# A change to a kernel

A Trainium2 kernel in raw Bass for eight cores. Each change is traced through the code before it is run; then its result is given, and at the end why.

## The inputs

From the reference program:

~~~python
kernel_name = 'mk_seq_preln_d1_jaxref_1024_325dd4'
def setup_inputs(seed: int = 0):
    np.random.seed(seed)
    _w = jnp.asarray
    def _L0_attn_setup():
        import jax, jax.numpy as jnp
        import numpy as np
        DIM = 1024
        HEADS = 16
        GROUPS = 4
        DIM_HEAD = 64
        INNER = HEADS * DIM_HEAD
        KV_DIM = 2 * DIM_HEAD * GROUPS
        B, N = (4, 2048)
        EPS = 1e-06
        def _layernorm(x, scale, bias, eps=EPS):
            mu = jnp.mean(x, axis=-1, keepdims=True)
            var = jnp.mean(jnp.square(x - mu), axis=-1, keepdims=True)
            return (x - mu) * jax.lax.rsqrt(var + eps) * scale + bias
        key = jax.random.key(seed)
        ks = jax.random.split(key, 10)
        lecun = lambda k, shape: jax.random.normal(k, shape, jnp.float32) * (1.0 / np.sqrt(shape[0]))
        return {'x': jax.random.normal(ks[0], (B, N, DIM), jnp.float32), 'ln_scale': jnp.ones((DIM,), jnp.float32), 'ln_bias': jnp.zeros((DIM,), jnp.float32), 'Wq': lecun(ks[1], (DIM, INNER)), 'Wkv': lecun(ks[2], (DIM, KV_DIM)), 'qn_scale': jnp.ones((DIM_HEAD,), jnp.float32), 'qn_bias': jnp.zeros((DIM_HEAD,), jnp.float32), 'kn_scale': jnp.ones((DIM_HEAD,), jnp.float32), 'kn_bias': jnp.zeros((DIM_HEAD,), jnp.float32), 'Wout': lecun(ks[3], (INNER, DIM))}
    _L0_attn_in = _L0_attn_setup()
    def _L0_ffn_setup():
        import jax, jax.numpy as jnp
        import numpy as np
        EMBED_DIM = 1024
        HIDDEN = 4 * EMBED_DIM
        BATCH, SEQ = (4, 4096)
        EPS = 1e-05
        def _quant_weight(w):
            s = jnp.clip(jnp.mean(jnp.abs(w)), EPS, None)
            wq = jnp.clip(jnp.round(w / s), -1.0, 1.0) * s
            return w + jax.lax.stop_gradient(wq - w)
        def _quant_act(x):
            scale = 127.0 / jnp.clip(jnp.max(jnp.abs(x), axis=-1, keepdims=True), EPS, None)
            xq = jnp.clip(jnp.round(x * scale), -128.0, 127.0) / scale
            return x + jax.lax.stop_gradient(xq - x)
        def _bitlinear(x, w):
            return jnp.einsum('bsi,oi->bso', _quant_act(x), _quant_weight(w))
        key = jax.random.key(seed)
        k1, k2, k3 = jax.random.split(key, 3)
        x = jax.random.normal(k1, (BATCH, SEQ, EMBED_DIM), dtype=jnp.float32)
        w1 = jax.random.normal(k2, (HIDDEN, EMBED_DIM), dtype=jnp.float32) * (1.0 / np.sqrt(EMBED_DIM))
        w2 = jax.random.normal(k3, (EMBED_DIM, HIDDEN), dtype=jnp.float32) * (1.0 / np.sqrt(HIDDEN))
        return {'x': x, 'w1': w1, 'w2': w2}
    _L0_ffn_in = _L0_ffn_setup()
    _d = {
        "L0_attn_x": _L0_attn_in["x"],
        "L0_attn_ln_scale": _L0_attn_in["ln_scale"],
        "L0_attn_ln_bias": _L0_attn_in["ln_bias"],
        "L0_attn_Wq": _L0_attn_in["Wq"],
        "L0_attn_Wkv": _L0_attn_in["Wkv"],
        "L0_attn_qn_scale": _L0_attn_in["qn_scale"],
        "L0_attn_qn_bias": _L0_attn_in["qn_bias"],
        "L0_attn_kn_scale": _L0_attn_in["kn_scale"],
        "L0_attn_kn_bias": _L0_attn_in["kn_bias"],
        "L0_attn_Wout": _L0_attn_in["Wout"],
        "L0_ffn_w1": _L0_ffn_in["w1"],
        "L0_ffn_w2": _L0_ffn_in["w2"],
    }
    _x0 = _d["L0_attn_x"]
    _d["L0_attn_x"] = jax.random.normal(jax.random.fold_in(jax.random.key(seed), 1), (16, 2048, 1024), dtype=_x0.dtype)
    del _x0
    return _d
~~~

## The kernel

This version passes the check below. Parts that the changes do not touch are left out, as marked.

~~~python
import numpy as np
import ml_dtypes
from contextlib import ExitStack
import concourse.bass as bass
import concourse.mybir as mybir
from concourse.bass_utils import run_bass_kernel_spmd
from concourse.alu_op_type import AluOpType as OP
F32 = mybir.dt.float32
BF16 = mybir.dt.bfloat16
F16 = mybir.dt.float16
F8 = mybir.dt.float8e4
AF = mybir.ActivationFunctionType
AX = mybir.AxisListType
NSEQ, N, D, NH, NG, DH, HID = 2, 2048, 1024, 16, 4, 64, 4096
NT = NSEQ * N // 128
# ... lines 16 to 23 stand in the diff
        self.order = {e: [] for e in ("pe", "act", "dve", "pool", "sp")}
        self.count = {}
        self.value = {}
        self.bank = {}
        self.due = []
        self.now = 0
    def put(self, engine, kind, *ix):
        name = kind + (str(ix[-1] % SLOTS[kind]) if kind in SLOTS else "")
        self.count[name] = self.count.get(name, 0) + 1
        self.value[(kind, *ix)] = (name, self.count[name] * (16 if kind in DMA else 1))
        self.order[engine].append((kind, *ix))
        if kind in PE_JOBS:
            self.bank[(kind, *ix)] = len(self.bank)
    def at(self, delay, engine, kind, *ix):
        self.due.append((self.now + delay, engine, kind, *ix))
# ... lines 39 to 49 left out
    def need(self, *job):
        if job not in self.value:
            self.flush(until=job)
        assert job in self.value, job
def make_plan():
    pl = Plan()
# ... lines 56 to 62 stand in the diff
        for T in range(4 * b, 4 * b + 4):
# ... lines 64 to 76 stand in the diff
            for t in range(T - 3, T + 1):
                put("dve", "KN", t)
# ... lines 79 to 81 left out
    def q(T, h):
# ... lines 83 to 86 left out
        if h == 1:
# ... lines 88 to 90 left out
            at(2, "dve", "QN", T)
    def qt(T):
# ... lines 93 to 104 stand in the diff
        put("dve", "WOE", T, h)
        if h == 1:
# ... lines 107 to 109 left out
    def yt(T):
# ... lines 111 to 125 left out
    def f2(T, h, k):
# ... lines 127 to 130 left out
        if k == 3:
            put("dve", "F2E", T, h)
# ... lines 133 to 139 stand in the diff
        return [(2.0, f2, T, h, k) for h in (0, 1) for k in range(4)]
    def HT(T):
        return [(0.6, ht, T, j) for j in range(4)]
    def Q(T):
        return [(2.0, q, T, h) for h in (0, 1)]
    def WO(T):
        return [(2.0, wo, T, h) for h in (0, 1)]
    def sg_user(i):
# ... lines 148 to 183 stand in the diff
        if b < 3:
            x_norm(b + 1)
            if b < 2:
# ... lines 187 to 207 stand in the diff
                jobs += [(0.0, x_norm, b)]
                if b < 7:
                    jobs += [(0.0, x_in, b + 1)]
# ... lines 211 to 254 stand in the diff
                i = 128 * p + 2 * k
# ... lines 256 to 272 stand in the diff
                spent += cost
                pos += 1
# ... lines 275 to 280 left out
        self.q, self.plan, self.sems, self.passed = q, plan, sems, {}
    def wait_ge(self, *job):
        name, value = self.plan.value[job]
        if self.passed.get(name, 0) < value:
            self.q.wait_ge(self.sems[name], value)
            self.passed[name] = value
def build_program(detect_races=True):
# ... lines 288 to 290 left out
    pl = make_plan()
    x_in = nc.dram_tensor("x", [NSEQ * N, D], F32, kind="ExternalInput").ap()
    wq_in = nc.dram_tensor("wq", [D, D], F32, kind="ExternalInput").ap()
    wkv_in = nc.dram_tensor("wkv", [D, 512], F32, kind="ExternalInput").ap()
    wout_in = nc.dram_tensor("wout", [D, D], F32, kind="ExternalInput").ap()
    w1t_in = nc.dram_tensor("w1t", [D, HID], F32, kind="ExternalInput").ap()
    w2t_in = nc.dram_tensor("w2t", [HID, D], F32, kind="ExternalInput").ap()
    ln2_in = nc.dram_tensor("ln2", [128, 16], F32, kind="ExternalInput").ap()
    qkn_in = nc.dram_tensor("qkn", [128, 4], F32, kind="ExternalInput").ap()
    qkr_in = nc.dram_tensor("qkr", [128, 256], F32, kind="ExternalInput").ap()
    idb_in = nc.dram_tensor("idb", [128, 128], BF16, kind="ExternalInput").ap()
    idh_in = nc.dram_tensor("idh", [128, 128], F16, kind="ExternalInput").ap()
# ... lines 303 to 316 stand in the diff
    V = sb("V", 2 * 4 * 16 * 65, BF16).rearrange("p (s g k d) -> p s g k d", s=2, g=4, k=16)
    QB = [sb(f"QB{i}", 4096, BF16) for i in range(2)]
# ... lines 319 to 327 stand in the diff
    YB = sb("YB", 1024, F32)
    YQ = YB.bitcast(F16)[:, 0:1024]
    YT = YB.bitcast(BF16)[:, 1024:2048].rearrange("p (c w) -> p c w", w=128)
# ... lines 331 to 342 stand in the diff
    idh = sb("c_idh", 128, F16)
# ... lines 344 to 356 stand in the diff
    bs3 = col("bs3", 12)
    mvx = col("mvx", 2 * NT)
# ... lines 359 to 365 stand in the diff
    ssq = col("ssq", 32)
    rq = col("rq", 32)
# ... lines 368 to 374 left out
    PS = es.enter_context(nc.psum_tensor("PS", [128, 2 * 1024], F32))[:].rearrange("p (k w) -> p k w", w=1024)
# ... lines 376 to 378 left out
    def bank(dt, *job):
        k = pl.bank[job] % 2
        return PA[:, 512 * k:512 * k + 512] if dt == F32 else \
            PA.bitcast(dt)[:, 1024 * k:1024 * k + 1024]
# ... lines 383 to 385 left out
    sems = {name: es.enter_context(nc.semaphore("m_" + name)) for name in pl.count}
# ... lines 387 to 390 left out
    def _(q):
        sp = Queue(q, pl, sems)
        for kind, *ix in pl.order["sp"]:
            if kind == "CONST":
                for dst, src in ((idb, idb_in), (idh, idh_in), (ones, ones_in), (ln2, ln2_in),
                                 (qkn, qkn_in), (qkr, qkr_in)):
# ... lines 397 to 438 stand in the diff
                q.dma_start(out=scr_x[b], in_=HT).then_inc(sems["SPL"], 16)
            elif kind == "LXT":
                b, = ix
                sp.wait_ge("SPL", b)
                if b == 1:
                    sp.wait_ge("KV", 31)
                else:
                    sp.wait_ge("S", 128 * (b - 1) - 1)
                q.dma_start(out=QB[b % 2], in_=scr_x[b]).then_inc(sems["LXT"], 16)
            elif kind == "WQS":
                sp.wait_ge("WQC", 3)
                q.dma_start(out=scr_wq, in_=WR).then_inc(sems["WQS"], 16)
            elif kind == "WOS":
                sp.wait_ge("WOC", 3)
                q.dma_start(out=scr_wo, in_=WOB).then_inc(sems["WOS"], 16)
            elif kind == "WRO":
# ... lines 455 to 465 stand in the diff
                sp.wait_ge("F2E", T, 1)
                q.dma_start(out=y_out[128 * T:128 * T + 128], in_=X2[:, T % 4]).then_inc(sems[f"OUT{T % 4}"], 16)
        for T in range(NT - 4, NT):
            sp.wait_ge("OUT", T)
    @blk.tensor
    def _(q):
        pe = Queue(q, pl, sems)
# ... lines 473 to 477 left out
        q.wait_ge(sems["CONST"], 96)
        for kind, *ix in pl.order["pe"]:
# ... lines 480 to 519 left out
                ins.then_inc(sems["XT"], 1)
# ... lines 521 to 531 left out
                ins.then_inc(sems["KV"], 1)
            elif kind == "KT":
# ... lines 534 to 537 left out
                for pr in (0, 1):
                    for t in range(4):
                        ins = q.transpose(out=o[:, 512 * pr + 128 * t:512 * pr + 128 * t + 128],
                                          in_=KH[:, t, 128 * pr:128 * pr + 128], identity=idb)
                ins.then_inc(sems["KT"], 1)
            elif kind == "Q":
                T, h = ix
                p, t = divmod(T, 4)
                free("Q", T, h)
                if p == 0:
# ... lines 548 to 557 stand in the diff
                                   rhs=WRc[:, c, 512 * h:512 * h + 512], start=(c == 0), stop=(c == 7))
                ins.then_inc(sems["Q"], 1)
            elif kind == "QT":
                T, = ix
                free("QT", T)
                pe.wait_ge("QN", T)
                o = bank(BF16, "QT", T)
                for c in range(8):
                    ins = q.transpose(out=o[:, 128 * c:128 * c + 128], in_=QH[:, T % 2, 128 * c:128 * c + 128],
                                      identity=idb)
                ins.then_inc(sems["QT"], 1)
# ... lines 569 to 588 stand in the diff
                T, = ix
                free("YT", T)
                pe.wait_ge("YQ", T)
                o = bank(F16, "YT", T)
                for c in range(8):
                    ins = q.transpose(out=o[:, 128 * c:128 * c + 128], in_=YQ[:, 128 * c:128 * c + 128],
                                      identity=idh)
                ins.then_inc(sems["YT"], 1)
# ... lines 597 to 605 left out
                ins.then_inc(sems["F1"], 1)
# ... lines 607 to 614 left out
                ins.then_inc(sems["HT"], 1)
            elif kind in ("F2", "F2+"):
                T, h, k = (*ix, 0) if kind == "F2" else ix
                if k == 0:
                    free("F2", T, h)
                    pe.wait_ge("HTE", T, 3)
                    pe.wait_ge("WT", 1, 15)
                o = bank(F32, "F2", T, h)
                for c in range(8 * k, 8 * k + 8):
                    ins = q.matmul(out=o, lhsT=HTc[:, c], rhs=W2[:, c, 512 * h:512 * h + 512],
                                   start=(c == 0), stop=(c == 31))
                if k == 3:
                    ins.then_inc(sems["F2"], 1)
            elif kind == "WS":
# ... lines 629 to 634 stand in the diff
    @blk.scalar
    def _(q):
        act = Queue(q, pl, sems)
        seq = [0]
        def then(ins):
            ins.then_inc(aseq, 1)
            seq[0] += 1
            q.wait_ge(aseq, seq[0])
        for kind, *ix in pl.order["act"]:
# ... lines 644 to 662 left out
            elif kind == "RX":
                b, = ix
                act.wait_ge("BN", 4 * b + 3)
                v = mvx[:, 8 * b:8 * b + 8].rearrange("p (t k) -> p t k", k=2)[:, :, 1]
# ... lines 667 to 672 stand in the diff
                act.wait_ge("KV", T)
                if T >= 4:
                    act.wait_ge("KN", T - 4)
                act.wait_ge("ONES", 0)
# ... lines 677 to 679 left out
                q.activation(out=KR[:, T % 4], in_=o[:, 0:256], func=AF.Copy).then_inc(sems["KVE"], 1)
# ... lines 681 to 687 left out
            elif kind == "RQ":
# ... lines 689 to 691 left out
                then(q.activation(out=o, in_=ssq[:, 16 * (T % 2):16 * (T % 2) + 16], func=AF.Ln,
                                  bias=cst[:, 1:2], scale=1.0 / 64))
                q.activation(out=o, in_=o, func=AF.Exp, scale=-0.5).then_inc(sems["RQ"], 1)
            elif kind == "R3":
# ... lines 696 to 698 left out
                then(q.activation(out=o, in_=mv3[:, 2 * T + 1:2 * T + 2], func=AF.Ln, bias=cst[:, 2:3]))
                q.activation(out=o, in_=o, func=AF.Exp, scale=-0.5).then_inc(sems["R3"], 1)
# ... lines 701 to 713 stand in the diff
        pool = Queue(q, pl, sems)
        for kind, *ix in pl.order["pool"]:
            if kind == "ONES":
                q.memset(wsum, 0.0)
# ... lines 718 to 730 stand in the diff
                if T >= 1:
                    pool.wait_ge("QRD", T - 1)
                q.tensor_tensor(out=XQ, in0=XS[:, T % 2], in1=XS[:, T % 2],
                                op=OP.mult).then_inc(sems["QSQ"], 1)
    @blk.vector
    def _(q):
        dve = Queue(q, pl, sems)
        seq = [0]
        def then(ins):
            ins.then_inc(vseq, 1)
            seq[0] += 1
            q.wait_ge(vseq, seq[0])
        q.wait_ge(sems["CONST"], 96)
        for kind, *ix in pl.order["dve"]:
            if kind == "NRM":
                u, = ix
# ... lines 747 to 753 stand in the diff
                dn = den[:, 8 * (u % 2):8 * (u % 2) + 8].rearrange("p (r t) -> p r t", t=4)
                then(q.reciprocal(out=dn, in_=acc[:, :, :, 64]))
                for r in (0, 1):
                    ins = q.tensor_tensor(out=AO[:, :, 128 * c + 64 * r:128 * c + 64 * r + 64],
                                          in0=acc[:, r, :, 0:64],
                                          in1=dn[:, r].unsqueeze(2).broadcast_to([128, 4, 64]), op=OP.mult)
                ins.then_inc(sems["NRM"], 1)
# ... lines 761 to 772 left out
            elif kind == "BNE":
# ... lines 774 to 777 left out
                then(q.scalar_tensor_tensor(out=gsum[:, 0:1], in0=gsum[:, 0:1], scalar=8.0, in1=gsum[:, 3:4],
                                            op0=OP.mult, op1=OP.add))
                q.tensor_scalar(out=nbnd, in0=gsum[:, 0:1], scalar1=-0.125 * 1.02, scalar2=-0.5,
# ... lines 781 to 792 stand in the diff
                b, t = divmod(T, 4)
                dve.wait_ge("RX", b)
# ... lines 795 to 801 stand in the diff
                dve.wait_ge("XT", b, j)
                if j == 0 and b >= 2:
                    dve.wait_ge("SPL", b - 1)
                    dve.wait_ge("KV", 4 * b - 1)
                o = bank(BF16, "XT", b, j)
                xn = QBc[0] if b == 0 else HTx
                for k in (0, 1):
                    c = 2 * j + k
# ... lines 810 to 815 stand in the diff
                k = T // 4 % 2 * 16 + T % 4 * 4
                q.tensor_reduce(out=ssk[:, k:k + 4], in_=KS[:, T % 2].rearrange("p (g d) -> p g d", d=64),
                                axis=AX.X, op=OP.add).then_inc(sems["KRD"], 1)
# ... lines 819 to 832 left out
            elif kind == "KTE":
# ... lines 834 to 836 left out
                q.tensor_scalar(out=K[:, s, :, 512 * k:512 * k + 512],
                                in0=bank(BF16, "KT", b).rearrange("p (g n) -> p g n", g=2),
                                scalar1=qkn[:, 2:3], scalar2=qkn[:, 3:4], op0=OP.mult,
                                op1=OP.add).then_inc(sems["KTE"], 1)
            elif kind == "QE":
                T, h = ix
# ... lines 843 to 850 stand in the diff
                T, = ix
                dve.wait_ge("QSQ", T)
                q.tensor_reduce(out=ssq[:, 16 * (T % 2):16 * (T % 2) + 16],
                                in_=XQ.rearrange("p (g d) -> p g d", d=64),
                                axis=AX.X, op=OP.add).then_inc(sems["QRD"], 1)
# ... lines 856 to 865 left out
                                op=OP.mult).then_inc(sems["QN"], 1)
            elif kind == "QTE":
# ... lines 868 to 870 left out
                if p == 0 and t == 0:
                    dve.wait_ge("KV", 3)
                q.tensor_scalar(out=QBc[p % 2][:, :, 128 * t:128 * t + 128],
                                in0=bank(BF16, "QT", T).rearrange("p (c w) -> p c w", w=128),
                                scalar1=qkn[:, 0:1], scalar2=qkn[:, 1:2], op0=OP.mult,
                                op1=OP.add).then_inc(sems["QTE"], 1)
# ... lines 877 to 891 stand in the diff
                T, = ix
# ... lines 893 to 932 left out
                q.tensor_scalar(out=H[:, 512 * n:512 * n + 512], in0=bank(F32, "F1", T, n), scalar1=c1[:, T:T + 1],
                                scalar2=None, op0=OP.mult).then_inc(sems["F1E"], 1)
# ... lines 935 to 950 left out
                                op1=OP.add).then_inc(sems["HQ"], 1)
# ... lines 952 to 958 left out
                q.tensor_scalar(out=HT[:, 1024 * j:1024 * j + 1024], in0=bank(F16, "HT", T, j), scalar1=-RND,
                                scalar2=None, op0=OP.add).then_inc(sems["HTE"], 1)
            elif kind == "F2E":
                T, h = ix
                dve.wait_ge("F2", T, h)
                dve.wait_ge("HQ", T)
                q.scalar_tensor_tensor(out=X2[:, T % 4, 512 * h:512 * h + 512], in0=bank(F32, "F2", T, h),
                                       scalar=c2[:, T:T + 1], in1=X2[:, T % 4, 512 * h:512 * h + 512],
                                       op0=OP.mult, op1=OP.add).then_inc(sems["F2E"], 1)
            elif kind == "WKC":
                i, = ix
# ... lines 970 to 976 stand in the diff
                                          axis=AX.X, op=OP.add)
                then(ins)
                then(q.tensor_scalar(out=wmean, in0=wmean, scalar1=1.0 / 64, scalar2=None, op0=OP.mult))
                for c in range(4):
                    q.tensor_tensor(out=WKV[:, 4 * i + c, 0:256].rearrange("p (g d) -> p g d", d=64),
                                    in0=w[:, c, 0:256].rearrange("p (g d) -> p g d", d=64),
# ... lines 983 to 999 stand in the diff
                r = wred[:, 16 * m:16 * m + 16]
                then(q.tensor_reduce(out=r[:, 0:1], in_=bank(F32, "WS", m)[:, 0:16], axis=AX.X, op=OP.add))
                then(q.tensor_scalar(out=r[:, 1:2], in0=r[:, 0:1], scalar1=1.0 / (D * HID), scalar2=1e-5,
                                     op0=OP.mult, op1=OP.max))
                q.tensor_scalar(out=r[:, 2:3], in0=r[:, 1:2], scalar1=1.0 / 127, scalar2=None, op0=OP.mult)
# ... lines 1005 to 1017 stand in the diff
                                     op0=OP.is_lt, saturate=False))
                q.scalar_tensor_tensor(out=dst, in0=src, scalar=wred[:, 16 * m + 3:16 * m + 4], in1=dst,
                                       op0=OP.is_gt, op1=OP.subtract, saturate=False).then_inc(sems["WT"], 1)
# ... lines 1021 to 1039 left out
        ln2=np.ascontiguousarray(np.concatenate(
            [np.asarray(L["L0_attn_ln_scale"], np.float32).reshape(8, 128).T,
             np.asarray(L["L0_attn_ln_bias"], np.float32).reshape(8, 128).T], axis=1)),
        qkn=np.ascontiguousarray(np.stack([np.tile(a, 2) for a in norms], axis=1)),
        qkr=np.ascontiguousarray(np.tile(np.concatenate(norms)[None], (128, 1))),
# ... lines 1045 to 1062 left out
~~~

## The check

Each version is built for the chip and then run in the instruction-level simulator with its race detector on. The run must end, and the outputs must be finite and agree with the reference within bounds. A version can fail by a data race, a semaphore race, a deadlock, NaN or inf, wrong values, a read of memory that it has not written, or a refusal by the build. The simulator fills memory that was never written with NaN and refuses most reads of bytes that still belong to an earlier tile.

## Change 1, to the kernel above

~~~diff
--- before.py
+++ after.py
@@ -16,8 +16,8 @@
 NB = NSEQ * N // 512
 RND = 1536.0
 TABLES = "natural_log_exp_and_others"
-SLOTS = {"SG": 2, "LX": 4, "OUT": 4}
-DMA = ("CONST", "SG", "LX", "OUT", "SPL", "LXT", "WRO", "WRQ", "WQS", "WOS")
+SLOTS = {"SG": 6, "SH": 4, "LK": 8, "LX": 4, "LAO": 2, "OUT": 4}
+DMA = ("CONST", "SG", "SH", "LK", "LX", "LAO", "AOS", "OUT", "SPL", "LXT", "WRO", "WRQ", "WQS", "WOS")
 PE_JOBS = ("XT", "KV", "KT", "Q", "QT", "AT", "WO", "YT", "F1", "HT", "F2", "WS")
 class Plan:
     def __init__(self):
@@ -56,7 +56,7 @@
     put, at = pl.put, pl.at
     def x_in(b):
         for T in range(4 * b, 4 * b + 4):
-            put("sp", "LX", T)
+            put("sp", "LK", T)
             put("dve", "BN", T)
         put("act", "RX", b)
     def x_norm(b):
@@ -64,13 +64,13 @@
             put("dve", "XN", T)
     def xt(b, j):
         put("pe", "XT", b, j)
-        put("dve", "XTE", b, j)
+        put("act" if b < 4 else "dve", "XTE", b, j)
         if j == 3 and b > 0:
             put("sp", "SPL", b)
     def kv(T):
         put("pe", "KV", T)
         put("act", "KVE", T)
-        put("pool", "KSQ", T)
+        put("dve", "KSQ", T)
         put("dve", "KRD", T)
         if T % 4 == 3:
             put("act", "RK", T // 4)
@@ -93,12 +93,13 @@
         pl.need("QN", T)
         put("pe", "QT", T)
         put("dve", "QTE", T)
+    def lao(T):
+        put("sp", "LAO", T)
     def at_(T):
-        pl.need("NRM", 8 * (T // 4) + 7)
         put("pe", "AT", T)
         put("dve", "ATE", T)
     def wo(T, h):
-        pl.need("LX", 32 + T)
+        pl.need("LX", T)
         if T and h == 0:
             pl.need("YQ", T - 1)
         put("pe", "WO", T, h)
@@ -133,7 +134,7 @@
             if h == 1:
                 put("sp", "OUT", T)
                 if T + 4 < NT:
-                    at(1, "sp", "LX", 36 + T)
+                    at(1, "sp", "LX", T + 4)
     def F1(T):
         return [(2.0, f1, T, n) for n in range(8)]
     def F2(T):
@@ -148,36 +149,48 @@
         if i < 2:
             return ("dve", "WKC", i)
         if i < 6:
-            return ("dve", "WQC", i - 2)
+            return ("pool", "WQC", i - 2)
         if i < 10:
             return ("act", "WOC", i - 6)
-        m, r = divmod(i - 10, 32)
-        return ("act", "WA", m, r) if r < 16 else ("dve", "WT", m, r - 16)
+        if i < 42:
+            return ("act" if i % 2 else "dve", "WA" if i % 2 else "WD", (i - 10) // 16, (i - 10) % 16)
+        return ("dve", "WT", 0, i - 42)
     def weights(i):
-        job = sg_user(i)
-        put(*job)
-        if job[1] == "WQC" and job[2] == 3:
-            put("sp", "WQS", 0)
-        if job[1] == "WOC" and job[2] == 3:
-            put("sp", "WOS", 0)
-        if job[1] == "WA" and job[3] == 15:
-            put("pe", "WS", job[2])
-            put("dve", "WSE", job[2])
-        if i + 2 < 74:
-            put("sp", "SG", i + 2)
+        if i < 58:
+            job = sg_user(i)
+            if job[1] == "WQC":
+                put("dve", "WQM", job[2])
+            put(*job)
+            if job[1] == "WQC" and job[2] == 3:
+                put("sp", "WQS", 0)
+            if job[1] == "WOC" and job[2] == 3:
+                put("sp", "WOS", 0)
+            if i in (25, 41):
+                put("pe", "WS", job[2])
+                put("dve", "WSE", job[2])
+            if i + 6 < 58:
+                put("sp", "SG", i + 6)
+            if i >= 54:
+                put("sp", "SH", i - 54)
+        else:
+            r = i - 58
+            put("dve", "WT", 1, r)
+            if r + 4 < 16:
+                put("sp", "SH", r + 4)
     put("sp", "CONST", 0)
-    put("sp", "SG", 0)
-    put("sp", "SG", 1)
     put("pool", "ONES", 0)
     put("dve", "BND", 0)
     put("act", "BNA", 0)
     put("dve", "BNE", 0)
     x_in(0)
+    put("sp", "SG", 0)
+    put("sp", "SG", 1)
     weights(0)
     weights(1)
     x_norm(0)
     x_in(1)
-    weights(2)
+    for i in range(2, 6):
+        put("sp", "SG", i)
     for b in range(4):
         for j in range(4):
             xt(b, j)
@@ -187,21 +200,21 @@
                 x_in(b + 2)
         for T in range(4 * b, 4 * b + 4):
             kv(T)
-        weights(3 + 2 * b)
+        weights(2 + b)
         kt(b)
-        if b < 3:
-            weights(4 + 2 * b)
     for T in range(4):
         for h in (0, 1):
             q(T, h)
         if T > 1:
             qt(T - 2)
+        for i in range(3):
+            weights(6 + 3 * T + i)
     qt(2)
     qt(3)
     x_in(4)
-    stream = 10
+    stream = 18
     tail = []
-    for p in range(NB + 1):
+    for p in range(NB + 2):
         jobs = []
         if p == 0:
             for b in range(4, 8):
@@ -211,44 +224,47 @@
                 jobs += [(0.6, xt, b, j) for j in range(4)]
                 jobs += [(2.0, kv, T) for T in range(4 * b, 4 * b + 4)]
                 jobs += [(0.6, kt, b)]
+        A = 4 * (p + 1)
+        if p < 2:
+            jobs += [(0.0, put, "sp", "LXT", p + 1)]
+            jobs += Q(A) + Q(A + 1) + [(0.6, qt, A)] + Q(A + 2) + [(0.6, qt, A + 1)] + Q(A + 3)
+            jobs += [(0.6, qt, A + 2), (0.6, qt, A + 3)]
+            if p == 1:
+                jobs += [(0.0, put, "sp", "WRO", 2), (0.0, lao, 0), (0.0, lao, 1)]
+                jobs += [(0.0, put, "sp", "LX", t) for t in range(4)]
         else:
-            T = 4 * (p - 1)
-            jobs += tail[:4] + [(0.6, at_, T)] + WO(T) + [(0.6, at_, T + t) for t in (1, 2, 3)]
-            jobs += [(0.6, yt, T)] + WO(T + 1) + F1(T) + tail[4:]
-            jobs += [(0.6, yt, T + 1)] + WO(T + 2) + F1(T + 1) + HT(T) + F2(T)
+            T = 4 * (p - 2)
+            jobs += tail[:4] + [(0.6, at_, T), (0.0, lao, T + 2)] + WO(T) + [(0.6, at_, T + 1), (0.0, lao, T + 3)]
+            jobs += [(0.6, yt, T)] + WO(T + 1) + F1(T) + tail[4:] + [(0.6, at_, T + 2)]
+            jobs += [(0.6, yt, T + 1)] + WO(T + 2) + F1(T + 1) + HT(T) + F2(T) + [(0.6, at_, T + 3)]
             jobs += [(0.6, yt, T + 2)] + WO(T + 3)
             if p < NB - 1:
-                jobs += [(0.0, put, "sp", "WRQ", p + 1), (0.0, put, "sp", "LXT", p + 1)]
+                jobs += [(0.0, put, "sp", "WRQ", p), (0.0, put, "sp", "LXT", p + 1)]
             jobs += F1(T + 2) + HT(T + 1) + F2(T + 1) + [(0.6, yt, T + 3)]
             if p < NB - 1:
-                A = T + 8
                 jobs += Q(A) + Q(A + 1) + Q(A + 2) + [(0.6, qt, A)] + Q(A + 3) + [(0.6, qt, A + 1)]
                 jobs += [(0.0, put, "sp", "WRO", p + 1)]
             jobs += F1(T + 3) + HT(T + 2) + F2(T + 2)
             if p < NB - 1:
                 jobs += [(0.6, qt, A + 2), (0.6, qt, A + 3)]
+            if p <= NB:
+                jobs += [(0.0, lao, T + 4), (0.0, lao, T + 5)]
             jobs += HT(T + 3)
             tail = F2(T + 3)
-            if p == NB:
+            if p == NB + 1:
                 jobs += tail
-        if p == 0:
-            jobs += [(0.0, put, "sp", "LXT", 1)]
-            jobs += Q(4) + Q(5) + Q(6) + [(0.6, qt, 4)] + Q(7) + [(0.6, qt, t) for t in (5, 6, 7)]
-            jobs += [(0.0, put, "sp", "WRO", 1)]
-            jobs += [(0.0, put, "sp", "LX", 32 + t) for t in range(4)]
         total = sum(j[0] for j in jobs)
         pos, spent, granted = 0, 0.0, 0.0
         bonus = 5.0
-        base = (total - (4 * bonus if 0 < p < NB else 0)) / 64
+        base = (total - (4 * bonus if 1 < p < NB else 0)) / 64
         for k in range(64):
             pl.now += 1
             gelu = any(d[2] == "GEL" and d[0] <= pl.now for d in pl.due)
             pl.flush()
-            if p == 0:
-                if stream < 74:
-                    weights(stream)
-                    stream += 1
-            granted += base + (bonus if gelu and p < NB else 0.0)
+            if p < 2 and k % 2 == 0 and stream < 74:
+                weights(stream)
+                stream += 1
+            granted += base + (bonus if gelu and 1 < p < NB else 0.0)
             mid = (spent + granted) / 2
             last = k == 63
             if p < NB:
@@ -256,17 +272,19 @@
                 for kt2 in (i, i + 1):
                     put("pe", "S", kt2)
                     put("act", "EXP", kt2)
-            while pos < len(jobs) and spent + jobs[pos][0] / 2 < mid and not (k == 0 and jobs[pos][1] == at_):
+            while pos < len(jobs) and spent + jobs[pos][0] / 2 < mid:
                 cost, fn, *args = jobs[pos]
                 fn(*args)
                 spent += cost
                 pos += 1
-            if p < NB or k == 0:
+            if p < NB or (p == NB and k == 0):
                 for kt2 in (128 * p + 2 * k - 2, 128 * p + 2 * k - 1):
                     if kt2 >= 0:
                         put("pe", "PV", kt2)
                         if kt2 % 16 == 15:
                             put("dve", "NRM", kt2 // 16)
+                        if kt2 % 128 == 127:
+                            put("sp", "AOS", kt2 // 128)
             while pos < len(jobs) and (last or spent + jobs[pos][0] / 2 < granted):
                 cost, fn, *args = jobs[pos]
                 fn(*args)
@@ -303,14 +321,16 @@
     ones_in = nc.dram_tensor("ones", [128, 128], F32, kind="ExternalInput").ap()
     y_out = nc.dram_tensor("y", [NSEQ * N, D], F32, kind="ExternalOutput").ap()
     scr_x = nc.dram_tensor("scr_x", [NB, 128, 4096], BF16).ap()
+    scr_ao = nc.dram_tensor("scr_ao", [NB, 128, 4096], BF16).ap()
     scr_wq = nc.dram_tensor("scr_wq", [128, 8192], BF16).ap()
     scr_wo = nc.dram_tensor("scr_wo", [128, 8192], BF16).ap()
     def sb(name, width, dt):
         return es.enter_context(nc.sbuf_tensor(name, [128, width], dt))[:]
-    W1 = sb("W1", 8 * HID, F8).rearrange("p (c w) -> p c w", w=HID)
+    W1f = sb("W1", 8 * HID, F8)
+    W1 = W1f.rearrange("p (c w) -> p c w", w=HID)
+    WOB = W1f.bitcast(BF16)[:, 8192:16384]
     W2f = sb("W2", 32 * D, F8)
     W2 = W2f.rearrange("p (c w) -> p c w", w=D)
-    WOB = W2f.bitcast(BF16)[:, 0:8192]
     WR = sb("WR", 8192, BF16)
     WRc = WR.rearrange("p (c w) -> p c w", w=D)
     K = sb("K", 2 * 2 * N, BF16).rearrange("p (s g n) -> p s g n", s=2, g=2)
@@ -319,9 +339,12 @@
     QBc = [a.rearrange("p (c w) -> p c w", w=512) for a in QB]
     WKV = QBc[1]
     P = sb("P", 4 * 1024, BF16).rearrange("p (k w) -> p k w", w=1024)
-    AO = sb("AO", 4 * 1024, BF16).rearrange("p (t w) -> p t w", w=1024)
+    AOf = sb("AO", 4 * 1024, BF16)
+    AO = AOf.rearrange("p (t w) -> p t w", w=1024)
     XS = sb("XS", 2 * 1024, F32).rearrange("p (k w) -> p k w", w=1024)
-    AOT = XS.rearrange("p k w -> p (k w)").bitcast(BF16).rearrange("p (t c w) -> p t c w", t=4, c=8)
+    XSb = XS.rearrange("p k w -> p (k w)").bitcast(BF16)
+    AOL = XSb[:, 0:2048].rearrange("p (k w) -> p k w", w=1024)
+    AOT = XSb[:, 2048:4096].rearrange("p (k c w) -> p k c w", k=2, c=8)
     XQ = sb("XQ", 1024, F32)
     X2 = sb("X2", 4 * 1024, F32).rearrange("p (k w) -> p k w", w=1024)
     XC = sb("XC", 1024, F32)
@@ -331,12 +354,15 @@
     KR = YB.rearrange("p (k w) -> p k w", w=256)
     KS = XC.rearrange("p (k w) -> p k w", w=256)
     H = sb("H", HID, F32)
-    SG = H.rearrange("p (k w) -> p k w", w=2048)
     HQ = sb("HQ", HID, F16)
     XN = HQ.bitcast(BF16).rearrange("p (t w) -> p t w", w=1024)
     HT = sb("HT", HID, BF16)
     HTc = HT.rearrange("p (c w) -> p c w", w=128)
     HTx = HT.rearrange("p (c w) -> p c w", w=512)
+    SG = [W2f.bitcast(F32)[:, 2048 * k:2048 * k + 2048] for k in range(4)] + \
+        [H[:, 2048 * k:2048 * k + 2048] for k in range(2)]
+    SH = [SG[4], SG[5], HQ.bitcast(F32), HT.bitcast(F32)]
+    XK = [X2[:, k] for k in range(4)] + [W1f.bitcast(F32)[:, 1024 * k:1024 * k + 1024] for k in range(4)]
     QH = sb("QH", 2 * 1024, BF16).rearrange("p (k w) -> p k w", w=1024)
     KH = QH[:, 0].rearrange("p (t w) -> p t w", w=256)
     idb = sb("c_idb", 128, BF16)
@@ -344,13 +370,13 @@
     ones = sb("c_ones", 128, F32)
     ln2 = sb("c_ln2", 16, F32)
     qkn = sb("c_qkn", 4, F32)
-    qkr = sb("c_qkr", 256, F32)
+    qkr = AOf.bitcast(F32)[:, 0:256]
     cols = {}
     def col(name, width):
         cols[name] = sb("s_" + name, width, F32)
         return cols[name]
     cst = col("cst", 3)
-    gtmp = col("gtmp", 256)
+    gtmp = AOf.bitcast(F32)[:, 256:512]
     gsum = col("gsum", 8)
     nbnd = col("nbnd", 1)
     bst = col("bst", 24).rearrange("p (k w) -> p k w", w=12)
@@ -359,7 +385,7 @@
     rx = col("rx", NT)
     wsum = col("wsum", 32)
     wmean = col("wmean", 16)
-    gmean = col("gmean", 32)
+    gmean = col("gmean", 128)
     wred = col("wred", 32)
     ssk = col("ssk", 32)
     rk = col("rk", 32)
@@ -397,42 +423,69 @@
                     q.dma_start(out=dst, in_=src).then_inc(sems["CONST"], 16)
             elif kind == "SG":
                 i, = ix
-                slot = SG[:, i % 2]
+                slot = SG[i % 6]
+                if 6 <= i < 8:
+                    sp.wait_ge("WKC", i - 6)
+                elif 8 <= i < 12:
+                    sp.wait_ge("WQC", i - 8)
+                elif 12 <= i < 16:
+                    sp.wait_ge("WOC", i - 12)
+                elif 16 <= i < 48:
+                    sp.wait_ge("WA" if i % 2 else "WD", (i - 16) // 16, (i - 16) % 16)
+                elif i >= 48:
+                    sp.wait_ge("WT", 0, i - 48)
                 if i < 2:
                     q.dma_start(out=slot.rearrange("p (c w) -> p c w", w=512),
                                 in_=wkv_in[512 * i:512 * i + 512].rearrange("(c p) w -> p c w", p=128)
-                                ).then_inc(sems[f"SG{i % 2}"], 16)
-                    continue
-                if i < 4:
-                    sp.wait_ge("WKC", i - 2)
-                elif i < 8:
-                    sp.wait_ge("WQC", i - 4)
-                elif i < 12:
-                    sp.wait_ge("WOC", i - 8)
-                elif (i - 12) % 32 < 16:
-                    sp.wait_ge("WA", (i - 12) // 32, (i - 12) % 32)
-                else:
-                    sp.wait_ge("WT", (i - 12) // 32, (i - 12) % 32 - 16)
-                if i < 10:
-                    w_in, r = (wq_in, i - 2) if i < 6 else (wout_in, i - 6)
-                else:
-                    w_in, r = (w1t_in, (i - 10) % 16) if i < 42 else (w2t_in, (i - 42) % 16)
-                if 10 <= i < 42:
-                    q.dma_start(out=slot, in_=w_in[128 * (r // 2):128 * (r // 2) + 128,
-                                                   2048 * (r % 2):2048 * (r % 2) + 2048]
-                                ).then_inc(sems[f"SG{i % 2}"], 16)
-                else:
+                                ).then_inc(sems[f"SG{i % 6}"], 16)
+                elif i < 10 or 26 <= i < 42:
+                    w_in, r = (wq_in, i - 2) if i < 6 else (wout_in, i - 6) if i < 10 else (w2t_in, i - 26)
                     q.dma_start(out=slot.rearrange("p (c w) -> p c w", w=1024),
                                 in_=w_in[256 * r:256 * r + 256].rearrange("(c p) w -> p c w", p=128)
-                                ).then_inc(sems[f"SG{i % 2}"], 16)
+                                ).then_inc(sems[f"SG{i % 6}"], 16)
+                else:
+                    r = (i - 10) % 16
+                    q.dma_start(out=slot, in_=w1t_in[128 * (r // 2):128 * (r // 2) + 128,
+                                                     2048 * (r % 2):2048 * (r % 2) + 2048]
+                                ).then_inc(sems[f"SG{i % 6}"], 16)
+            elif kind == "SH":
+                r, = ix
+                if r >= 4:
+                    sp.wait_ge("WT", 1, r - 4)
+                elif r < 2:
+                    sp.wait_ge("WT", 0, (10, 11)[r])
+                elif r == 2:
+                    sp.wait_ge("XT", 7, 3)
+                else:
+                    sp.wait_ge("SPL", 7)
+                    sp.wait_ge("KV", 31)
+                q.dma_start(out=SH[r % 4].rearrange("p (c w) -> p c w", w=1024),
+                            in_=w2t_in[256 * r:256 * r + 256].rearrange("(c p) w -> p c w", p=128)
+                            ).then_inc(sems[f"SH{r % 4}"], 16)
+            elif kind == "LK":
+                T, = ix
+                if T >= 8:
+                    sp.wait_ge("XN", T - 8)
+                q.dma_start(out=XK[T % 8], in_=x_in[128 * T:128 * T + 128]).then_inc(sems[f"LK{T % 8}"], 16)
             elif kind == "LX":
-                j, = ix
-                if j >= 36:
-                    sp.wait_ge("OUT", j - 36)
-                elif j >= 4:
-                    sp.wait_ge("XN", j - 4)
-                T = j % 32
-                q.dma_start(out=X2[:, j % 4], in_=x_in[128 * T:128 * T + 128]).then_inc(sems[f"LX{j % 4}"], 16)
+                T, = ix
+                if T >= 4:
+                    sp.wait_ge("OUT", T - 4)
+                else:
+                    sp.wait_ge("XN", 31)
+                q.dma_start(out=X2[:, T % 4], in_=x_in[128 * T:128 * T + 128]).then_inc(sems[f"LX{T % 4}"], 16)
+            elif kind == "AOS":
+                p, = ix
+                sp.wait_ge("NRM", 8 * p + 7)
+                q.dma_start(out=scr_ao[p], in_=AOf).then_inc(sems["AOS"], 16)
+            elif kind == "LAO":
+                T, = ix
+                sp.wait_ge("AOS", T // 4)
+                sp.wait_ge("QN", min(4 * (T // 4) + 11, NT - 1))
+                if T >= 2:
+                    sp.wait_ge("AT", T - 2)
+                q.dma_start(out=AOL[:, T % 2], in_=scr_ao[T // 4, :, 1024 * (T % 4):1024 * (T % 4) + 1024]
+                            ).then_inc(sems[f"LAO{T % 2}"], 16)
             elif kind == "SPL":
                 b, = ix
                 sp.wait_ge("XTE", b, 3)
@@ -455,11 +508,11 @@
                 p, = ix
                 sp.wait_ge("WOS", 0)
                 sp.wait_ge("WQS", 0)
-                sp.wait_ge("Q", min(4 * p + 3, NT - 1), 1)
+                sp.wait_ge("Q", 4 * p + 3, 1)
                 q.dma_start(out=WR, in_=scr_wo).then_inc(sems["WRO"], 16)
             elif kind == "WRQ":
                 p, = ix
-                sp.wait_ge("WO", 4 * (p - 1) - 1, 1)
+                sp.wait_ge("WO", 4 * p - 5, 1)
                 q.dma_start(out=WR, in_=scr_wq).then_inc(sems["WRQ"], 16)
             elif kind == "OUT":
                 T, = ix
@@ -548,10 +601,10 @@
                     pe.wait_ge("XTE", 0, 3)
                 else:
                     pe.wait_ge("LXT", p)
-                if p < 2:
+                if p < 3:
                     pe.wait_ge("WQC", 3)
                 else:
-                    pe.wait_ge("WRQ", p)
+                    pe.wait_ge("WRQ", p - 1)
                 o = bank(F32, "Q", T, h)
                 for c in range(8):
                     ins = q.matmul(out=o, lhsT=QBc[p % 2][:, c, 128 * t:128 * t + 128],
@@ -569,20 +622,20 @@
             elif kind == "AT":
                 T, = ix
                 free("AT", T)
-                pe.wait_ge("NRM", 8 * (T // 4) + 7)
+                pe.wait_ge("LAO", T)
                 o = bank(BF16, "AT", T)
                 for c in range(8):
-                    ins = q.transpose(out=o[:, 128 * c:128 * c + 128], in_=AO[:, T % 4, 128 * c:128 * c + 128],
+                    ins = q.transpose(out=o[:, 128 * c:128 * c + 128], in_=AOL[:, T % 2, 128 * c:128 * c + 128],
                                       identity=idb)
                 ins.then_inc(sems["AT"], 1)
             elif kind == "WO":
                 T, h = ix
                 free("WO", T, h)
                 pe.wait_ge("ATE", T)
-                pe.wait_ge("WRO", min(T // 4 + 1, NB - 1))
+                pe.wait_ge("WRO", min(T // 4 + 2, NB - 1))
                 o = bank(F32, "WO", T, h)
                 for c in range(8):
-                    ins = q.matmul(out=o, lhsT=AOT[:, T % 4, c], rhs=WRc[:, c, 512 * h:512 * h + 512],
+                    ins = q.matmul(out=o, lhsT=AOT[:, T % 2, c], rhs=WRc[:, c, 512 * h:512 * h + 512],
                                    start=(c == 0), stop=(c == 7))
                 ins.then_inc(sems["WO"], 1)
             elif kind == "YT":
@@ -629,6 +682,7 @@
                 m, = ix
                 free("WS", m)
                 pe.wait_ge("WA", m, 15)
+                pe.wait_ge("WD", m, 14)
                 o = bank(F32, "WS", m)
                 q.matmul(out=o[:, 0:16], lhsT=ones, rhs=wsum[:, 16 * m:16 * m + 16],
                          start=True, stop=True).then_inc(sems["WS"], 1)
@@ -667,6 +721,19 @@
                 o = rx[:, 4 * b:4 * b + 4]
                 then(q.activation(out=o, in_=v, func=AF.Ln, bias=cst[:, 0:1], scale=float(1.0 + 1e-6)))
                 q.activation(out=o, in_=o, func=AF.Exp, scale=-0.5).then_inc(sems["RX"], 1)
+            elif kind == "XTE":
+                b, j = ix
+                act.wait_ge("XT", b, j)
+                if j == 0 and b >= 2:
+                    act.wait_ge("SPL", b - 1)
+                    act.wait_ge("KV", 4 * b - 1)
+                o = bank(BF16, "XT", b, j)
+                xn = QBc[0] if b == 0 else HTx
+                for k in (0, 1):
+                    c = 2 * j + k
+                    ins = q.activation(out=xn[:, c], in_=o[:, 512 * k:512 * k + 512], func=AF.Identity,
+                                       bias=ln2[:, 8 + c:9 + c], scale=ln2[:, c:c + 1])
+                ins.then_inc(sems["XTE"], 1)
             elif kind == "KVE":
                 T, = ix
                 s, kt = divmod(T, 16)
@@ -701,13 +768,14 @@
             elif kind == "WOC":
                 i, = ix
                 act.wait_ge("SG", 6 + i)
-                q.activation(out=WOB[:, 2048 * i:2048 * i + 2048], in_=SG[:, i % 2],
+                q.activation(out=WOB[:, 2048 * i:2048 * i + 2048], in_=SG[i],
                              func=AF.Copy).then_inc(sems["WOC"], 1)
             elif kind == "WA":
                 m, r = ix
-                act.wait_ge("SG", 10 + 32 * m + r)
+                act.wait_ge("SG", 10 + 16 * m + r)
                 act.wait_ge("ONES", 0)
-                q.activation(out=SG[:, r % 2], in_=SG[:, r % 2], func=AF.Abs,
+                w = SG[(10 + 16 * m + r) % 6]
+                q.activation(out=w, in_=w, func=AF.Abs,
                              accum_out=wsum[:, 16 * m + r:16 * m + r + 1]).then_inc(sems["WA"], 1)
     @blk.gpsimd
     def _(q):
@@ -718,13 +786,13 @@
                 for k, v in enumerate((1e-11, 1e-6, 1e-5)):
                     q.memset(cst[:, k:k + 1], v)
                 q.memset(V.rearrange("p s g k d -> p (s g k) d")[:, :, 64:65], 1.0).then_inc(sems["ONES"], 1)
-            elif kind == "KSQ":
-                T, = ix
-                pool.wait_ge("KVE", T)
-                if T >= 2:
-                    pool.wait_ge("KRD", T - 2)
-                q.tensor_tensor(out=KS[:, T % 2], in0=KR[:, T % 4], in1=KR[:, T % 4],
-                                op=OP.mult).then_inc(sems["KSQ"], 1)
+            elif kind == "WQC":
+                i, = ix
+                pool.wait_ge("WQM", i)
+                q.tensor_tensor(out=WR[:, 2048 * i:2048 * i + 2048].rearrange("p (g d) -> p g d", d=64),
+                                in0=SG[2 + i].rearrange("p (g d) -> p g d", d=64),
+                                in1=gmean[:, 32 * i:32 * i + 32].unsqueeze(2).broadcast_to([128, 32, 64]),
+                                op=OP.subtract).then_inc(sems["WQC"], 1)
             elif kind == "QSQ":
                 T, = ix
                 pool.wait_ge("QE", T, 1)
@@ -747,7 +815,7 @@
                 p, c = divmod(u, 8)
                 dve.wait_ge("PV", 16 * u + 15)
                 if c == 0 and p:
-                    dve.wait_ge("AT", 4 * p - 1)
+                    dve.wait_ge("AOS", p - 1)
                 if u >= 2:
                     dve.wait_ge("NRM", u - 2)
                 acc = PVr[:, :, 0:260].rearrange("p r (t d) -> p r t d", d=65)
@@ -781,12 +849,12 @@
                                 op0=OP.mult, op1=OP.add).then_inc(sems["BNE"], 1)
             elif kind == "BN":
                 T, = ix
-                dve.wait_ge("LX", T)
+                dve.wait_ge("LK", T)
                 if T >= 2:
                     dve.wait_ge("BN", T - 2)
                 st = bst[:, T % 2]
-                q.bn_stats(out=st[:, 0:6], in_=X2[:, T % 4, 0:512])
-                then(q.bn_stats(out=st[:, 6:12], in_=X2[:, T % 4, 512:1024]))
+                q.bn_stats(out=st[:, 0:6], in_=XK[T % 8][:, 0:512])
+                then(q.bn_stats(out=st[:, 6:12], in_=XK[T % 8][:, 512:1024]))
                 q.bn_aggr(out=mvx[:, 2 * T:2 * T + 2], in_=st).then_inc(sems["BN"], 1)
             elif kind == "XN":
                 T, = ix
@@ -795,7 +863,7 @@
                 dve.wait_ge("BN", T)
                 if b:
                     dve.wait_ge("XT", b - 1, 3)
-                q.tensor_scalar(out=XN[:, t], in0=X2[:, T % 4], scalar1=mvx[:, 2 * T:2 * T + 1],
+                q.tensor_scalar(out=XN[:, t], in0=XK[T % 8], scalar1=mvx[:, 2 * T:2 * T + 1],
                                 scalar2=rx[:, T:T + 1], op0=OP.subtract, op1=OP.mult).then_inc(sems["XN"], 1)
             elif kind == "XTE":
                 b, j = ix
@@ -810,6 +878,13 @@
                     ins = q.tensor_scalar(out=xn[:, c], in0=o[:, 512 * k:512 * k + 512], scalar1=ln2[:, c:c + 1],
                                           scalar2=ln2[:, 8 + c:9 + c], op0=OP.mult, op1=OP.add)
                 ins.then_inc(sems["XTE"], 1)
+            elif kind == "KSQ":
+                T, = ix
+                dve.wait_ge("KVE", T)
+                if T >= 2:
+                    dve.wait_ge("KRD", T - 2)
+                q.tensor_tensor(out=KS[:, T % 2], in0=KR[:, T % 4], in1=KR[:, T % 4],
+                                op=OP.mult).then_inc(sems["KSQ"], 1)
             elif kind == "KRD":
                 T, = ix
                 dve.wait_ge("KSQ", T)
@@ -843,8 +918,8 @@
                 dve.wait_ge("Q", T, h)
                 if T >= 2:
                     dve.wait_ge("QN", T - 2)
-                if T >= 8:
-                    dve.wait_ge("WO", 4 * (T // 4) - 5, 1)
+                if T >= 12:
+                    dve.wait_ge("WO", 4 * (T // 4) - 9, 1)
                 q.tensor_copy(out=XS[:, T % 2, 512 * h:512 * h + 512],
                               in_=bank(F32, "Q", T, h)).then_inc(sems["QE"], 1)
             elif kind == "QRD":
@@ -877,15 +952,15 @@
             elif kind == "ATE":
                 T, = ix
                 dve.wait_ge("AT", T)
-                dve.wait_ge("QN", min(4 * (T // 4) + 7, NT - 1))
-                if T >= 4:
-                    dve.wait_ge("WO", T - 4, 1)
-                q.tensor_copy(out=AOT[:, T % 4], in_=bank(BF16, "AT", T).rearrange("p (c w) -> p c w", w=128)
+                dve.wait_ge("QN", min(4 * (T // 4) + 11, NT - 1))
+                if T >= 2:
+                    dve.wait_ge("WO", T - 2, 1)
+                q.tensor_copy(out=AOT[:, T % 2], in_=bank(BF16, "AT", T).rearrange("p (c w) -> p c w", w=128)
                               ).then_inc(sems["ATE"], 1)
             elif kind == "WOE":
                 T, h = ix
                 dve.wait_ge("WO", T, h)
-                dve.wait_ge("LX", 32 + T)
+                dve.wait_ge("LX", T)
                 q.tensor_tensor(out=X2[:, T % 4, 512 * h:512 * h + 512], in0=bank(F32, "WO", T, h),
                                 in1=X2[:, T % 4, 512 * h:512 * h + 512], op=OP.add).then_inc(sems["WOE"], 1)
             elif kind == "BN3":
@@ -970,7 +1045,7 @@
                 dve.wait_ge("SG", i)
                 if i:
                     dve.wait_ge("WKC", i - 1)
-                w = SG[:, i % 2].rearrange("p (c w) -> p c w", w=512)
+                w = SG[i].rearrange("p (c w) -> p c w", w=512)
                 for c in range(4):
                     ins = q.tensor_reduce(out=wmean[:, 4 * c:4 * c + 4],
                                           in_=w[:, c, 0:256].rearrange("p (g d) -> p g d", d=64),
@@ -983,17 +1058,12 @@
                                     in1=wmean[:, 4 * c:4 * c + 4].unsqueeze(2).broadcast_to([128, 4, 64]),
                                     op=OP.subtract)
                 q.tensor_copy(out=WKV[:, 4 * i:4 * i + 4, 256:512], in_=w[:, :, 256:512]).then_inc(sems["WKC"], 1)
-            elif kind == "WQC":
+            elif kind == "WQM":
                 i, = ix
                 dve.wait_ge("SG", 2 + i)
-                if i:
-                    dve.wait_ge("WQC", i - 1)
-                w = SG[:, i % 2].rearrange("p (g d) -> p g d", d=64)
-                then(q.tensor_reduce(out=gmean, in_=w, axis=AX.X, op=OP.add))
-                then(q.tensor_scalar(out=gmean, in0=gmean, scalar1=1.0 / 64, scalar2=None, op0=OP.mult))
-                q.tensor_tensor(out=WR[:, 2048 * i:2048 * i + 2048].rearrange("p (g d) -> p g d", d=64), in0=w,
-                                in1=gmean.unsqueeze(2).broadcast_to([128, 32, 64]),
-                                op=OP.subtract).then_inc(sems["WQC"], 1)
+                m = gmean[:, 32 * i:32 * i + 32]
+                then(q.tensor_reduce(out=m, in_=SG[2 + i].rearrange("p (g d) -> p g d", d=64), axis=AX.X, op=OP.add))
+                q.tensor_scalar(out=m, in0=m, scalar1=1.0 / 64, scalar2=None, op0=OP.mult).then_inc(sems["WQM"], 1)
             elif kind == "WSE":
                 m, = ix
                 dve.wait_ge("WS", m)
@@ -1005,13 +1075,24 @@
                 q.tensor_scalar(out=r[:, 3:4], in0=r[:, 1:2], scalar1=0.5, scalar2=None, op0=OP.mult)
                 q.tensor_scalar(out=r[:, 4:5], in0=r[:, 1:2], scalar1=-0.5, scalar2=None,
                                 op0=OP.mult).then_inc(sems["WSE"], 1)
+            elif kind == "WD":
+                m, r = ix
+                dve.wait_ge("SG", 10 + 16 * m + r)
+                dve.wait_ge("ONES", 0)
+                q.tensor_reduce(out=wsum[:, 16 * m + r:16 * m + r + 1], in_=SG[(10 + 16 * m + r) % 6], axis=AX.X,
+                                op=OP.add, apply_absolute_value=True).then_inc(sems["WD"], 1)
             elif kind == "WT":
                 m, r = ix
-                dve.wait_ge("SG", 26 + 32 * m + r)
                 dve.wait_ge("WSE", m)
-                if m == 1:
+                if m == 0:
+                    dve.wait_ge("SG", 42 + r)
                     dve.wait_ge("WOS", 0)
-                src = SG[:, r % 2]
+                    dve.wait_ge("XN", 31)
+                    src = SG[r % 6]
+                else:
+                    dve.wait_ge("SH", r)
+                    dve.wait_ge("WT", 0, 15)
+                    src = SH[r % 4]
                 dst = W1[:, r // 2, 2048 * (r % 2):2048 * (r % 2) + 2048] if m == 0 else \
                     W2f[:, 2048 * r:2048 * r + 2048]
                 then(q.tensor_scalar(out=dst, in0=src, scalar1=wred[:, 16 * m + 4:16 * m + 5], scalar2=None,
~~~

### Trace

1. Hunks in order.
   - SLOTS/DMA: SG gets 6 slots; SH 4, LK 8, LAO 2; AOS is new.
   - Plan: `x_in` uses LK. XTE goes to ACT for b<4. KSQ moves from Pool to DVE. `lao` is added. WQC goes to Pool, with WQM on DVE. The abs sums split into WA (odd) and WD (even). WT 1 is fed by SH.
   - Attention output is consumed two blocks later, through `scr_ao`; the loop runs NB+2 = 10 passes.
   - Buffers: WOB in the upper half of W1f, SG 0-3 in W2f, SG 4-5 in H. SH uses H, HQ and HT; XK uses X2 and the lower half of W1f. AOL/AOT are the halves of XS. qkr and gtmp sit in AO; gmean grows to 128.
   - SP, PE, ACT, Pool and DVE bodies follow these names.

2. Sizes. W2f is 32768 bytes, which is 4 slots of 8192. H is 16384, two slots; HQ and HT are 8192 each. XK 4-7 take W1f bytes 0-16383, and WOB is bf16 8192:16384, bytes 16384-32767, so they are disjoint. XS is 8192 bytes: AOL is exactly `XS[:, 0]` and AOT exactly `XS[:, 1]`. Two 1024-byte columns go and gmean adds 384, so SBUF shrinks.

3. Startup on SP: CONST, LK 0-3, SG 0, SG 1, SG 6, SG 7, LK 4-7, SG 2-5. Does SG 6 ahead of SG 2 block? It waits WKC 0, which needs only SG 0. DVE order is BND, BNE, BN 0-3, WKC 0, WKC 1, so it proceeds. The semaphore of slot 0 counts SG 0 then SG 6, as `count` does.

4. SG reuse: the user of slot i%6 is i-6.
   - i=6 waits WKC 0, i=8 WQC 0, i=12 WOC 0.
   - i=16 is even and waits WD 0,0, the user of 10. i=31 waits WA 0,15, the user of 25. i=47 waits WA 1,15. i=48 waits WT 0,0 and i=57 WT 0,9.
   - Sources: 26-41 give w2t r=0-15, and 42 gives w1t r=0. Both match their users.
   - WQC on Pool reads SG without its own wait, but `pool.wait_ge("WQM", i)` follows DVE's SG wait. Its operands are all in SBUF, legal for GpSimd. Each WQM has its own 32 columns of gmean.

5. Sums: WA covers odd r, WD even r. WS waits `WA m,15` and `WD m,14`, so all 16 columns of `wsum` are written. Both wait ONES, which zeroes them. WS is emitted at i=25 (m=0) and i=41 (m=1), where those jobs exist.

6. WT and SH.
   - WT 0,r overwrites XK and WOB. It waits `WOS` and `XN 31`. Can XN 31 stand behind WT 0,0 in DVE order? Pass 0 issues stream items at even k from 18, so i=42 comes at k=48. `x_norm(7)` follows 33 units of jobs out of 62.4, granted 0.975 per k, hence about k=34. It is earlier; no cycle.
   - Pass 1 covers 50-73 by k=46, before F1 starts in pass 2.
   - SH 0 and 1 wait WT 0,10 and 11, the last users of slots 4 and 5. SH 2 waits XT 7,3, the last reader of XN in HQ. SH 3 waits SPL 7 and KV 31, the readers of HT. SH 4 waits WT 1,0.
   - WT 1 writes W2f only after WT 0,15, when slots 0-3 are read out.

7. X loads. LK 8 waits XN 0, and XN waits BN, so both readers are covered. LK 20 in pass 0 waits XN 12, emitted earlier. LX 0-3 wait XN 31; LX T≥4 waits OUT T-4. `wo` asks for LX T, put in pass 1 or by `at`, and `need` flushes it.

8. XTE now has two incrementing engines: ACT for values 1-16, DVE for 17-32. Can DVE's 17th arrive before ACT's 16th? DVE XTE 4,0 has `dve.wait_ge("SPL", b - 1)`, SPL 3, and SP issued that after `sp.wait_ge("XTE", b, 3)` = 16. It also waits KV 15 and XT 4,0, behind PE's own waits for block 3. Thus no wait for 16 or less can be met by a DVE increment. HTx writes are ordered by the same SPL/KV waits. ACT reads `ln2` after XT, which PE issues after CONST 96. PSUM bf16 reads are legal, and identity is in every table set, by the Trainium skill's ScalarE page.

9. KSQ on DVE: KSQ T waits KVE T, and KVE T waits KN T-4 of the previous block, put earlier on DVE. KRD follows on KSQ's semaphore; KS slots wait KRD T-2. No cycle.

10. AO aliases: qkr arrives under CONST, which DVE awaits. NRM 0 is the first later write. Exponentials need `nbnd` from BNE, and PV needs the exponentials, so NRM 0 appears to follow BND/BNA/BNE; the body lines of BND, BNA and EXP are left out. A use of qkr after the bounds is not visible, and KTE scales with `qkn`.

11. AO through DRAM. AOS 0 is emitted in pass 1 at k=0, behind NRM 7. NRM 8 waits AOS 0, so AO is not overwritten early and only one AOS is in flight. `scr_ao[p]` is [128,4096], and LAO takes the 1024 columns of T%4, matching AO's t axis. LAO waits AOS T//4 before reading, as the DMA page's completion rule asks.
    - LAO 0: QN 11, emitted before it in pass 1. LAO 2 waits AT 0, LAO 3 AT 1. LAO 4, at the end of pass 2, waits AOS 1 (k=0), QN 15 and AT 2. LAO 28 in pass 8 waits AOS 7, emitted at k=0. Pass 9 adds 30 and 31.
    - QE 12 writes XS after WO 4·3-9=3,1. WO 3 follows ATE 3, which follows AT 3, so both halves are free. QE 28 waits WO 19. QE 8-11 need nothing, as LAO 0 and ATE 0 wait QN 11.
    - ATE 2 waits WO 0,1 for its AOT slot; WO(T) precedes at_(T+2) in the jobs.

12. WR: Q blocks 0-2 use WQC. WRO 2 waits Q 11,1. WO 0-3 use it. WRQ 2 waits WO 3,1; Q block 3 waits WRQ 2; WRO 3 waits Q 15,1. At the end, WRQ 6 waits WO 19, Q block 7 follows, WRO 7 serves WO 20-31. `min(T // 4 + 2, 7)` agrees.

13. QB: LXT 2 waits S 127, the last reader of QB[0]. Has LXT 1 landed by then? PE waited for it at Q 4, ahead of S 127 in its order. LXT 3 waits S 255 likewise.

14. Every printed wait names a job placed earlier in the plan, `QSQ` T's wait for `QRD` T-1 aside, which itself waits only for `QSQ` T-1, so blocking queues cannot close a cycle. WT 1 reads H, HQ and HT ahead of the F1E/HQ/HTE writes on DVE, and F1E waits `WT` 1,15 before the first of these writes. The Trainium skill gives ScalarE/VectorE strict FIFO order, so the HQ and HTE writes, later on DVE, stand behind that wait too.

15. Weighing: no fault was found. The riskiest access is LAO's write into XS slot 0, closed by `sp.wait_ge("QN", min(4 * (T // 4) + 11, NT - 1))` one way and QE's WO wait the other. Next is XTE's two-engine count, closed by SPL 3. The remaining doubt lies in unprinted uses of qkr, gtmp and `free`. The forecast is a pass.

Verdict before the run: it passes the check (chance of passing: 82 in 100).

### Result

The version passed the check.

## Why change 1 passed

A near version deadlocked:

~~~text
DeadlockException: Deadlock detected!
simulate(): machine quiescent with 5 timeline(s) still parked — deadlock:
  Core 0: SP waits for ACT, ACT waits for SP.
  Core 0: SP is stuck at I-117 (EventSemaphore, just before kernel.py:448): m_WA (Sem142) is 2 and must be >= 3. ACT I-20423 (Activation, kernel.py:778) would add 1, but comes 1 instruction after I-20422, where ACT is stuck; 13 more instructions would add to it.
  Core 0: ACT is stuck at I-20422 (EventSemaphore, just before kernel.py:778): m_SG3 (Sem120) is 32 and must be >= 64. SP I-118 (DMACopy, kernel.py:448) would add 16, but comes 1 instruction after I-117, where SP is stuck; 7 more instructions would add to it.
[cut]
~~~

From that version to this one:

~~~diff
--- before.py
+++ after.py
@@ -208,7 +208,6 @@
         if T > 1:
             qt(T - 2)
-        weights(6 + T)
-        weights(10 + 2 * T)
-        weights(11 + 2 * T)
+        for i in range(3):
+            weights(6 + 3 * T + i)
     qt(2)
     qt(3)
@@ -229,5 +228,6 @@
         if p < 2:
             jobs += [(0.0, put, "sp", "LXT", p + 1)]
-            jobs += Q(A) + Q(A + 1) + Q(A + 2) + [(0.6, qt, A)] + Q(A + 3) + [(0.6, qt, A + t) for t in (1, 2, 3)]
+            jobs += Q(A) + Q(A + 1) + [(0.6, qt, A)] + Q(A + 2) + [(0.6, qt, A + 1)] + Q(A + 3)
+            jobs += [(0.6, qt, A + 2), (0.6, qt, A + 3)]
             if p == 1:
                 jobs += [(0.0, put, "sp", "WRO", 2), (0.0, lao, 0), (0.0, lao, 1)]
~~~

The place most easily broken is the issue order of the `SG` loads on SP during the first four `q` tiles. Each `weights(i)` puts its user and then `put("sp", "SG", i + 6)`. SP is one blocking queue, so no refill of one of the six slots may stand ahead of the load that its freeing job needs. The line `weights(6 + 3 * T + i)` issues 6 to 17 in ascending order, hence loads 12 to 23 in ascending order. `SG` 15, put by `weights(9)`, stands ahead of `SG` 21, put by `weights(15)`.

The near version called `weights(6 + T)`, `weights(10 + 2 * T)` and `weights(11 + 2 * T)`. At T = 2 it put `SG` 14, 20 and 21, and only at T = 3 `SG` 15. `SG` 21 waits for `WA` 0,5, the third `WA`: "m_WA (Sem142) is 2 and must be >= 3". `WA` 0,5 reads `SG` 15, which that order made the fourth load of slot 3 (after 3, 9 and 21), so it waits for 64, while only 3 and 9 had landed: "m_SG3 (Sem120) is 32 and must be >= 64". SP and ACT therefore held each other.

The deciding rule comes from the code: a blocking queue must not place a slot's refill before the load that its freeing job needs. The message confirms the pair of waits.

The trace in hindsight. The forecast was right. The deciding claim is step 14, "Every printed wait names a job placed earlier in the plan". It holds here but for `QSQ` T's wait for `QRD` T-1, which closes no cycle, and for the `SG` loads it is the very property the near version lacked, since there `WA` 0,5 was placed before the `SG` 15 it reads. The claim was not worked through the 6 to 17 trips: step 4 checked which job frees each slot, and step 3 only the startup order on SP. The pass settles, for the simulator, the left-out uses of `qkr`, `gtmp` and `free` left open in steps 10 and 15. Timing on a chip was not run.

To carry over. When a multi-slot staging ring is refilled from one blocking DMA queue and its users are spread over several engines, list the loads in issue order and check that each slot's loads ascend and that no refill precedes the load its freeing job reads.
